# A change to a kernel

A Trainium2 kernel in Tile for eight cores. Each change is traced through the code before it is run; then its result is given, and at the end why.

## The inputs

The reference program's inputs, by name, type and shape, before any split over the cores:

~~~text
L0_attn_a_x: bfloat16 [2, 2048, 256]
L0_attn_a_w_qkv: bfloat16 [256, 768]
L0_attn_a_w_out: bfloat16 [256, 256]
L0_attn_a_pos_bias: bfloat16 [44, 16]
L0_attn_a_scale_embed: bfloat16 [44, 16]
L0_attn_a_if_gain: bfloat16 [16]
L0_attn_b_Wqkv: bfloat16 [256, 768]
L0_attn_b_Wo: bfloat16 [256, 256]
L0_ffn_W1: bfloat16 [8, 1024, 256]
L0_ffn_b1: bfloat16 [8, 1024]
L0_ffn_W2: bfloat16 [8, 256, 1024]
L0_ffn_b2: bfloat16 [8, 256]
~~~

## The kernel

This version passes the check below.

~~~python
import numpy as np
import ml_dtypes
import concourse.bass as bass
from concourse import mybir
BF = mybir.dt.bfloat16
F32 = mybir.dt.float32
AF = mybir.ActivationFunctionType
ALU = mybir.AluOpType
GROUP = [list(range(8))]
DIAG = [128, 96, 384]
EPS = 1e-5
LO, HI = 1e-26, 1e26
def input_shard_spec():
    w = ("core_a", "core_b", "hbm")
    return {
        "L0_ffn_W1": (w, None, None),
        "L0_ffn_b1": (w, None),
        "L0_ffn_W2": (w, None, None),
        "L0_ffn_b2": (w, None),
    }
def _consts():
    p = np.arange(128)
    c = {}
    c["ident"] = np.eye(128)
    e = np.arange(16)
    c["hmask"] = np.concatenate([p[:, None] // 16 + 8 * ct == e[None, :] for ct in range(2)], 1).astype(float)
    gs = np.zeros((128, 128))
    gm = np.zeros((128, 2))
    for h in range(16):
        gs[h, p // 16 == h % 8] = 1.0
        gm[h, h // 8] = 1.0
    c["gsel"] = gs
    c["gmask"] = gm
    return c
BANKS = [[0, 1, 2], [3, 4, 10], [5, 6, 7], [8, 9]]
def _rope():
    inv = 1.0 / 10000.0 ** (np.arange(0, 16, 2, dtype=np.float32) / 16)
    fr = np.outer(np.arange(2048, dtype=np.float32), inv)
    emb = np.concatenate([fr, fr], -1)
    e = np.arange(128) % 16
    tab = np.stack([np.cos(emb).T[e], np.sin(emb).T[e]], 1)
    return tab.reshape(128, 2, 4, 512).transpose(2, 0, 1, 3)
def kernel(tc, ins, outs):
    nc = tc.nc
    bf = ml_dtypes.bfloat16
    cdict = _consts()
    offs, n = {}, 0
    for k, v in cdict.items():
        offs[k] = (n, n + v.shape[1])
        n += v.shape[1]
    cb_dram = nc.inline_tensor(np.concatenate(list(cdict.values()), 1).astype(bf), name="cbf")
    rope_dram = nc.inline_tensor(_rope().astype(bf), name="crope")
    indc = np.zeros((11, 4, 3))
    for b, gs in enumerate(BANKS):
        for u, g in enumerate(gs):
            indc[g, b, u] = 1.0
    ind_dram = nc.inline_tensor(indc.astype(bf), name="cind")
    fl = np.ones((8, 128, 2), np.float32)
    for r in (0, 4):
        fl[r, :, 0] = 0.0
        fl[r, :96, 1] = 0.0
    flag_dram = nc.inline_tensor(fl, name="cflag")
    deltas = list(range(41)) + DIAG
    tt = np.arange(512).reshape(4, 128).T
    neg_dram = nc.inline_tensor(np.where(tt[:, :, None] < np.array(deltas), -1e30, 0.0).astype(np.float32), name="cneg")
    x_d = ins["L0_attn_a_x"].rearrange("b t c -> (b t) c")
    out_d = outs[0].rearrange("b t c -> (b t) c")
    pid = nc.sync.partition_id()
    pidv = nc.vector.partition_id()
    with tc.sbuf_pool(name="per", bufs=1) as per, tc.sbuf_pool(name="wk", bufs=2) as wk, \
            tc.psum_pool(name="psm", bufs=1) as psm, \
            tc.tile_pool(name="dr", bufs=1, space=bass.MemoryType.DRAM) as dr:
        cnt = [0]
        state = {"mm": [6, 7, 0, 1], "i": 0}
        def bank(b, shape, dt=F32):
            cnt[0] += 1
            return psm.tile(shape, dt, name=f"ps{cnt[0]}", offset=2048 * b)
        def mm(shape, dt=F32):
            l = state["mm"]
            state["i"] += 1
            return bank(l[state["i"] % len(l)], shape, dt)
        def AP(t, dims):
            return bass.AP(tensor=t.tensor, offset=t.offset, ap=[list(t.ap[0])] + dims)
        xb = per.tile([128, 7, 256], BF, name="xb")
        hs = nc.s_assert_within((pid * 512 + 3712) & 4095, 0, 3712,
                                skip_runtime_bounds_check_because="a multiple of 512 plus 128, modulo 4096, is at most 3712")
        nc.sync.dma_start(out=xb[:, 0:3, :], in_=x_d[bass.ds(hs, 384), :].rearrange("(n p) c -> p n c", p=128))
        x_own = x_d[bass.ds(pid * 512, 512), :].rearrange("(n p) c -> p n c", p=128)
        nc.sync.dma_start(out=xb[:, 3:4, :], in_=x_own[:, 0:1, :])
        nc.sync.dma_start(out=xb[:, 4:7, :], in_=x_own[:, 1:4, :])
        flg = per.tile([128, 2], F32, name="flg")
        nc.sync.dma_start(out=flg[:], in_=flag_dram[bass.ds(pid, 1), :, :].rearrange("o p c -> (o p) c"))
        cb = per.tile([128, n], BF, name="cb")
        nc.scalar.dma_start(out=cb[:], in_=cb_dram[:, :])
        wa = per.tile([128, 2, 768], BF, name="wa")
        nc.scalar.dma_start(out=wa[:], in_=ins["L0_attn_a_w_qkv"].rearrange("(k p) n -> p k n", p=128))
        sem_in = per.tile([44, 16], BF, name="sem_in")
        nc.scalar.dma_start(out=sem_in[:], in_=ins["L0_attn_a_scale_embed"][:, :])
        warm = per.tile([1, 1], F32, name="warm")
        nc.vector.memset(warm[:], 0.0)
        nc.scalar.activation(warm[:], warm[:], AF.Exp)
        pbx = per.tile([11, 4, 32], BF, name="pbx")
        nc.vector.memset(pbx[:], 0.0)
        pb_d = ins["L0_attn_a_pos_bias"]
        for par in range(2):
            nc.sync.dma_start(out=pbx[5 * par:5 * par + 5, :, 0:16], in_=pb_d[0:40, :].rearrange("(g j u) h -> u g j h", g=5, u=2)[par])
        nc.sync.dma_start(out=pbx[10:11, :, 0:16], in_=pb_d[40:44, :].rearrange("(o j) h -> o j h", o=1))
        ind = per.tile([11, 4, 3], BF, name="ind")
        nc.sync.dma_start(out=ind[:], in_=ind_dram[:, :, :])
        gain = per.tile([16, 1], BF, name="gain")
        nc.sync.dma_start(out=gain[:], in_=ins["L0_attn_a_if_gain"].rearrange("(a b) -> a b", b=1))
        z = wk.tile([128, 2688], BF, name="Ph", bufs=3)
        nc.gpsimd.memset(z[:], 0.0)
        Dm = [dr.tile([128, 2688], BF, name=f"Dm{i}") for i in range(4)]
        Dh = dr.tile([40, 1280], BF, name="Dh")
        nc.sync.dma_start(out=Dh[:, :], in_=z[0:40, 0:1280])
        nc.sync.dma_start(out=Dm[0][:, :], in_=z[:])
        w12 = wk.tile([128, 2, 2048], BF, name="every")
        w1 = w12[:, 0, :].rearrange("p (a b) -> p a b", a=8)
        w2 = w12[:, 1, :].rearrange("p (a b) -> p a b", a=2)
        nc.sync.dma_start(out=w1, in_=ins["L0_ffn_W1"].rearrange("g (k p) n -> p (g k) n", p=128))
        nc.sync.dma_start(out=w2, in_=ins["L0_ffn_W2"].rearrange("g (k p) n -> p (g k) n", p=128))
        wo_raw = per.tile([128, 2, 256], BF, name="wo_raw")
        nc.sync.dma_start(out=wo_raw[:], in_=ins["L0_attn_a_w_out"].rearrange("(k p) n -> p k n", p=128))
        b1n = per.tile([8, 128], BF, name="b1n")
        nc.sync.dma_start(out=b1n[:], in_=ins["L0_ffn_b1"].rearrange("g (k p) -> (g k) p", p=128))
        b2 = per.tile([1, 256], BF, name="b2")
        nc.sync.dma_start(out=b2[:], in_=ins["L0_ffn_b2"][:, :])
        wbq = per.tile([128, 2, 768], BF, name="wbq")
        nc.sync.dma_start(out=wbq[:], in_=ins["L0_attn_b_Wqkv"].rearrange("(k p) n -> p k n", p=128))
        tabs = per.tile([128, 2, 512], BF, name="tabs")
        nc.sync.dma_start(out=tabs[:], in_=rope_dram[bass.ds(pid & 3, 1), :, :, :].rearrange("o p s t -> (o p) s t"))
        wob = per.tile([128, 2, 256], BF, name="wob")
        nc.sync.dma_start(out=wob[:], in_=ins["L0_attn_b_Wo"].rearrange("(k p) n -> p k n", p=128))
        for i in range(1, 4):
            nc.sync.dma_start(out=Dm[i][:, :], in_=z[:])
        def C(k):
            return cb[:, offs[k][0]:offs[k][1]]
        ident = C("ident")
        nhalf = per.tile([128, 8], F32, name="nhalf")
        nc.vector.memset(nhalf[:], -0.5)
        ones1 = per.tile([1, 168], BF, name="ones1")
        nc.vector.memset(ones1[:], 1.0)
        zrow = per.tile([1, 272], BF, name="zrow")
        nc.vector.memset(zrow[:], 0.0)
        onec = per.tile([128, 1], BF, name="onec")
        nc.vector.memset(onec[:], 1.0)
        kT = per.tile([128, 2, 896], BF, name="kT")
        qe = per.tile([128, 2, 600], BF, name="qe")
        qo = per.tile([128, 2, 600], BF, name="qo")
        for t_ in (qe, qo):
            nc.vector.memset(t_[:, :, 0:40], 0.0)
            nc.vector.memset(t_[:, :, 548:600], 0.0)
        VB = [per.tile([128, 4, 16, 17], BF, name=f"VB{c}") for c in range(4)]
        V = per.tile([128, 12, 16, 17], BF, name="V")
        nc.gpsimd.memset(V[:, :, :, 16:17], 1.0)
        for c in range(4):
            nc.gpsimd.memset(VB[c][:, :, :, 16:17], 1.0)
        recs = per.tile([128, 8, 16], F32, name="recs")
        hmf = per.tile([128, 8], F32, name="hmf")
        nc.gpsimd.tensor_copy(hmf[:], C("hmask")[:, 0:8])
        okt = per.tile([128, 8, 16], BF, name="okt")
        x2 = per.tile([128, 4, 256], F32, name="x2")
        M = per.tile([128, 2, 256], BF, name="M")
        bM = per.tile([1, 256], BF, name="bM")
        woa = per.tile([128, 2, 256], BF, name="woa")
        def ln_stats(xs, nb, nm):
            st = wk.tile([128, nb, 6], F32, name="st" + nm)
            mv = wk.tile([128, nb, 2], F32, name="mv" + nm)
            for b in range(nb):
                nc.vector.bn_stats(st[:, b, :], xs(b))
            for b in range(nb):
                nc.vector.bn_aggr(mv[:, b, :], st[:, b, :])
            ve = wk.tile([128, nb], F32, name="ve" + nm)
            nc.vector.tensor_scalar(ve[:], mv[:, :, 1], EPS, None, op0=ALU.add)
            return mv, ve
        def rstd(ve, nb, nm):
            rs = wk.tile([128, nb], F32, name="rs" + nm)
            nc.gpsimd.tensor_tensor(rs[:], ve[:], nhalf[:, 0:nb], op=ALU.pow)
            return rs
        def copy(act, dst, src):
            (nc.scalar.copy if act else nc.vector.tensor_copy)(dst, src)
        xT = per.tile([128, 2, 896], BF, name="xT")
        lnA = {}
        def stats_a(bl, nm):
            mv, ve = ln_stats(lambda b: xb[:, bl[b], :], len(bl), nm)
            rs = rstd(ve, len(bl), nm)
            for i, b in enumerate(bl):
                lnA[b] = (mv[:, i, 0:1], rs[:, i:i + 1])
        def norm_a(bl):
            tps = []
            for b, act in bl:
                xn = wk.tile([128, 256], BF, name="xna", bufs=4)
                nc.vector.tensor_scalar(xn[:], xb[:, b, :], *lnA[b], op0=ALU.subtract, op1=ALU.mult)
                tp = mm([128, 2, 128], BF)
                for k in range(2):
                    nc.tensor.transpose(tp[:, k, :], xn[:, 128 * k:128 * k + 128], ident)
                if act:
                    nc.scalar.copy(xT[:, :, 128 * b:128 * b + 128], tp[:])
                else:
                    tps.append((b, tp))
            for b, tp in tps:
                nc.vector.tensor_copy(xT[:, :, 128 * b:128 * b + 128], tp[:])
        def qproj(ct, a, b):
            ps = mm([128, 512])
            for k in range(2):
                nc.tensor.matmul(ps[:, 0:b - a], lhsT=wa[:, k, 128 * ct:128 * ct + 128], rhs=xT[:, k, 384 + a:384 + b], start=(k == 0), stop=(k == 1))
            copy(a > 0, qe[:, ct, 40 + a:40 + b], ps[:, 0:b - a])
            return lambda: nc.scalar.copy(qo[:, ct, 39 + a:39 + b], ps[:, 0:b - a])
        def kproj(ct, a, b, parts):
            ps = mm([128, 512])
            for k in range(2):
                nc.tensor.matmul(ps[:, 0:b - a], lhsT=wa[:, k, 256 + 128 * ct:384 + 128 * ct], rhs=xT[:, k, a:b], start=(k == 0), stop=(k == 1))
            return [lambda u=u, v=v: nc.scalar.copy(kT[:, ct, u:v], ps[:, u - a:v - a]) for (u, v) in parts]
        def vproj(b):
            a, nt = (128 * b, 128) if b < 7 else ((384 - 96 + 128 * (b - 7), 128) if b < 11 else (344, 40))
            ps = mm([128, 256])
            for k in range(2):
                nc.tensor.matmul(ps[0:nt, :], lhsT=xT[:, k, a:a + nt], rhs=wa[:, k, 512:768], start=(k == 0), stop=(k == 1))
            src = ps[0:nt, :].rearrange("p (h d) -> p h d", d=16)
            if b in (0, 1, 2, 7, 11):
                f = 1 if b == 7 else 0
                nc.scalar.activation(V[0:nt, b, :, 0:16], src, AF.Copy, scale=flg[0:nt, f:f + 1])
            else:
                nc.scalar.copy(V[0:nt, b, :, 0:16], src)
        wse = per.tile([128, 2, 44, 32], BF, name="wse")
        nc.gpsimd.memset(wse[:, :, :, 16:32], 0.0)
        def prep_wse():
            sprep = per.tile([44, 8, 16], BF, name="sprep")
            nc.gpsimd.tensor_copy(sprep[:], AP(sem_in[:], [[0, 8], [1, 16]]))
            seps = mm([128, 64])
            nc.tensor.matmul(seps[:, 0:44], lhsT=sprep[:].rearrange("p a b -> p (a b)"), rhs=ident[0:44, 0:44], start=True, stop=True)
            sew = per.tile([128, 44], F32, name="sew")
            def scale():
                nc.vector.tensor_scalar(sew[:], seps[:, 0:44], 1.0, 0.25, op0=ALU.add, op1=ALU.mult)
            def rest():
                for ct in range(2):
                    nc.gpsimd.tensor_tensor(wse[:, ct, :, 0:16], AP(C("hmask")[:, 16 * ct:16 * ct + 16], [[0, 44], [1, 16]]), AP(sew[:], [[1, 44], [0, 16]]), op=ALU.mult)
                for b in (0, 1, 2, 7, 11):
                    f = 1 if b == 7 else 0
                    nc.gpsimd.tensor_scalar(V[:, b, :, 16], V[:, b, :, 16], flg[:, f:f + 1], None, op0=ALU.mult)
            return scale, rest
        def prep_ffn():
            w2T = wk.tile([128, 8, 256], BF, name="w2T", bufs=1)
            for o8 in range(8):
                tp = mm([128, 2, 128], BF)
                for k in range(2):
                    nc.tensor.transpose(tp[:, k, :], w2[:, k, 128 * o8:128 * o8 + 128], ident)
                nc.scalar.copy(w2T[:, o8, :].rearrange("p (a b) -> p a b", a=2), tp[:])
            b1p = mm([128, 8], BF)
            nc.tensor.transpose(b1p[:], b1n[:], ident[0:8, 0:8])
            b1T = per.tile([128, 8], BF, name="b1T")
            nc.scalar.copy(b1T[:], b1p[:])
            yield
            for k in range(2):
                ps = mm([128, 256])
                for o8 in range(8):
                    nc.tensor.matmul(ps[:], lhsT=w1[:, o8, 128 * k:128 * k + 128], rhs=w2T[:, o8, :], start=(o8 == 0), stop=(o8 == 7))
                nc.scalar.copy(M[:, k, :], ps[:])
                yield
            ps = mm([1, 256])
            for o8 in range(8):
                nc.tensor.matmul(ps[:], lhsT=b1T[:, o8:o8 + 1], rhs=w2T[:, o8, :], start=(o8 == 0), stop=False)
                if o8 == 3:
                    yield
            nc.tensor.matmul(ps[:], lhsT=ident[0:1, 0:1], rhs=b2[:], start=False, stop=True)
            nc.scalar.copy(bM[:], ps[:])
        def prep_woa():
            gps = mm([128, 2])
            nc.tensor.matmul(gps[:], lhsT=C("gsel")[0:16, :], rhs=grhs[:], start=True, stop=True)
            gv = per.tile([128, 2], F32, name="gv")
            nc.scalar.copy(gv[:], gps[:])
            for k in range(2):
                nc.scalar.activation(woa[:, k, :], wo_raw[:, k, :], AF.Copy, scale=gv[:, k:k + 1])
        bMb = per.tile([128, 256], F32, name="bMb")
        def prep_bmb():
            ps = mm([128, 256])
            nc.tensor.matmul(ps[:], lhsT=ones1[:, 0:128], rhs=bM[:], start=True, stop=True)
            nc.scalar.copy(bMb[:], ps[:])
        wrot = per.tile([128, 2, 2, 16, 16], BF, name="wrot")
        grhs = per.tile([16, 2], BF, name="grhs")
        def prep_gain():
            gf = per.tile([16, 1], F32, name="gf")
            nc.gpsimd.tensor_copy(gf[:], gain[:])
            nc.gpsimd.tensor_scalar(grhs[:], C("gmask")[0:16, :], gf[:, 0:1], None, op0=ALU.mult)
        def prep_wrot():
            for k in range(2):
                src = wbq[:, k, 0:512].rearrange("p (w h d) -> p w h d", d=16, w=2)
                nc.gpsimd.tensor_scalar(wrot[:, k, :, :, 0:8], src[:, :, :, 8:16], -1.0, None, op0=ALU.mult)
                nc.gpsimd.tensor_copy(wrot[:, k, :, :, 8:16], src[:, :, :, 0:8])
        Phs, prods, pts = {}, {}, {}
        Phh = per.tile([40, 80, 16], BF, name="Phh")
        def products(i, ct, fine=False):
            n0 = 168 if i == 0 else 128
            s_lo = -40 if i == 0 else 128 * i
            d = n0 - 128
            prod = wk.tile([128, 44, 168], BF, name="prod", bufs=3)
            prods[i, ct] = prod
            kd = kT[:, ct, 384 + 128 * i - 128:384 + 128 * i]
            qd = qe[:, ct, 40 + 128 * i:168 + 128 * i]
            if d:
                nc.gpsimd.memset(prod[:, 41:44, 0:d], 0.0)
            nc.gpsimd.tensor_tensor(prod[:, 41:43, d:n0], AP(qd, [[0, 2], [1, 128]]), AP(kd, [[32, 2], [1, 128]]), op=ALU.mult)
            nc.gpsimd.tensor_tensor(prod[:, 43, d:n0], qd, kT[:, ct, 128 * i:128 + 128 * i], op=ALU.mult)
            for par in range(2):
                ns = 21 - par
                qs = (qe, qo)[par][:, ct, s_lo + 40:s_lo + 40 + n0]
                kk = kT[:, ct, 384 + s_lo:384 + s_lo + n0]
                pieces = [(nc.vector, 0, 8), (nc.vector, 8, ns)]
                if ct == 1 and par == 1:
                    pieces = [(nc.gpsimd, 16, 20), (nc.vector, 0, 8), (nc.vector, 8, 16)]
                if fine:
                    pieces = [(e, j, min(j + 4, b_)) for (e, a_, b_) in pieces for j in range(a_, b_, 4)]
                for (eng, j0, j1) in pieces:
                    eng.tensor_tensor(prod[:, par + 2 * j0:par + 2 * j1 - 1:2, 0:n0],
                                      bass.AP(tensor=qs.tensor, offset=qs.offset + 2 * j0, ap=[list(qs.ap[0]), [2, j1 - j0], [1, n0]]),
                                      AP(kk, [[0, j1 - j0], [1, n0]]), op=ALU.mult)
                    if eng is nc.vector:
                        yield
        SLOTS = [[8 * g + 2 * j for j in range(4)] for g in range(5)] + [[8 * g + 2 * j + 1 for j in range(4)] for g in range(5)] + [[40, 41, 42, 43]]
        scs, pTs = {}, {}
        def scores(i, ct):
            n0 = 168 if i == 0 else 128
            if ct == 0:
                scs[i] = [bank(2 + b, [128, 3, 168]) for b in range(4)]
                pTs[i] = wk.tile([128, 11, 168], BF, name="pT", bufs=1)
                for b in range(4):
                    nc.tensor.matmul(scs[i][b][:, :, 0:n0], lhsT=pbx[:].rearrange("g a b -> g (a b)"), rhs=AP(ind[:, b, :], [[1, 3], [0, n0]]), start=True, stop=False, skip_group_check=True)
            for b, gs in enumerate(BANKS):
                for u, g in enumerate(gs):
                    for j, sl in enumerate(SLOTS[g]):
                        nc.tensor.matmul(scs[i][b][32 * j:32 * j + 16, u, 0:n0], lhsT=wse[:, ct, sl, 0:16], rhs=prods[i, ct][:, sl, 0:n0],
                                         start=False, stop=(ct == 1), skip_group_check=True, tile_position=(0, 32 * j))
                if ct == 1:
                    for u, g in enumerate(gs):
                        if u == 0 and g != gs[-1] and gs[1] == g + 1:
                            m = 3 if gs[-1] == g + 2 else 2
                            nc.scalar.activation(pTs[i][:, g:g + m, 0:n0], scs[i][b][:, 0:m, 0:n0], AF.Exp)
                        elif g == 10:
                            nc.scalar.activation(pTs[i][:, g, 0:n0], scs[i][b][:, u, 0:n0], AF.Exp)
                if b == 1:
                    yield
        pbc = per.tile([128, 11], F32, name="pbc")
        def prep_pbc():
            ps = mm([128, 16], BF)
            nc.tensor.transpose(ps[:, 0:11], pbx[:].rearrange("g a b -> g (a b)"), ident[0:11, 0:11])
            nc.scalar.copy(pbc[:], ps[:, 0:11])
        def scores_seq(i, bks, per_step):
            pTs[i] = wk.tile([128, 11, 168], BF, name="pT", bufs=1)
            k = 0
            for b, gs in enumerate(BANKS):
                sc = bank(bks[b], [128, 3, 168])
                for u, g in enumerate(gs):
                    for ct in range(2):
                        for j, sl in enumerate(SLOTS[g]):
                            nc.tensor.matmul(sc[32 * j:32 * j + 32, u, 0:128], lhsT=wse[:, ct, sl, :], rhs=prods[i, ct][:, sl, 0:128],
                                             start=(ct == 0), stop=(ct == 1), skip_group_check=True, tile_position=(0, 32 * j))
                    nc.scalar.activation(pTs[i][:, g, 0:128], sc[:, u, 0:128], AF.Exp, bias=pbc[:, g:g + 1])
                    k += 1
                    if k % per_step == 0:
                        yield
        def to_keys(i, bks=(0, 1), act=True):
            jobs = [("m", 40 if i == 0 else 0, 128, bks)]
            if i == 0:
                jobs.append(("h", 0, 40, (6, 7)))
            todo = []
            for (nm, lo, nt, bb) in jobs:
                pts[i, nm] = pt = wk.tile([nt, 704], BF, name="pt" + nm, bufs=2 if nm == "m" else 1)
                tp = [bank(b_, [128, 8, 4, 32], BF) for b_ in bb]
                for u, gs in enumerate(([0, 1, 2, 3, 4, 10], [5, 6, 7, 8, 9])):
                    for v, g in enumerate(gs):
                        nc.tensor.transpose(tp[u][0:nt, v].rearrange("p a b -> p (a b)"), pTs[i][:, g, lo:lo + nt], ident)
                copy(act, AP(pt[:], [[128, 5], [32, 4], [1, 16]]), tp[0][0:nt, 0:5, :, 0:16])
                copy(act, AP(pt[:, 640:704], [[16, 4], [1, 16]]), tp[0][0:nt, 5, :, 0:16])
                copy(act, AP(pt[:, 16:704], [[128, 5], [32, 4], [1, 16]]), tp[1][0:nt, 0:5, :, 0:16])
                hold = Phh
                if nm == "m":
                    hold = Phs[i] = wk.tile([128, 168, 16], BF, name="Ph", bufs=3)
                todo.append((Dm[i][:, :] if nm == "m" else Dh[:, :], 2688 if nm == "m" else 1280, pt, nt, hold))
            for (dram, pitch, pt, nt, hold) in todo:
                sk = bass.AP(tensor=dram.tensor, offset=dram.offset, ap=[[pitch + 16, nt], [1, 656]])
                nc.sync.dma_start(out=sk, in_=pt[0:nt, 0:656])
            for (dram, pitch, pt, nt, hold) in todo:
                nc.sync.dma_start(out=hold[:].rearrange("p t h -> p (t h)"), in_=dram)
        xg = per.tile([128, 4, 2, 128], BF, name="xg")
        def attn_out(src, wo, xres, xdst, nm, bk, act, ok=None):
            rec = recs[:, ok] if ok is not None else wk.tile([128, 16], F32, name="rec" + nm)[:]
            nc.vector.reciprocal(rec, src[:, :, 16])
            at = wk.tile([128, 16, 16], BF, name="at")
            nc.vector.tensor_tensor(at[:], src[:, :, 0:16], AP(rec, [[1, 16], [0, 16]]), op=ALU.mult)
            yield
            tp = bank(bk, [128, 2, 128], BF)
            for k in range(2):
                nc.tensor.transpose(tp[:, k, :], at[:, 8 * k:8 * k + 8, :].rearrange("p a b -> p (a b)"), ident)
            aT = wk.tile([128, 2, 128], BF, name="aT")
            copy(act and nm == "B", aT[:], tp[:])
            yield
            ps = bank(bk, [128, 256])
            for k in range(2):
                nc.tensor.matmul(ps[:], lhsT=aT[:, k, :], rhs=wo[:, k, :], start=(k == 0), stop=(k == 1))
            nc.vector.tensor_tensor(xdst, ps[:], xres, op=ALU.add)
        def ffn_blk(x, dst, nm, bk, act):
            mv, ve = ln_stats(lambda b: x, 1, nm)
            xc = wk.tile([128, 256], BF, name="xc")
            nc.vector.tensor_scalar(xc[:], x, mv[:, 0, 0:1], None, op0=ALU.subtract)
            rs = rstd(ve, 1, nm)
            yield
            x1b = wk.tile([128, 256], F32, name="xb")
            nc.gpsimd.tensor_tensor(x1b[:], x, bMb[:], op=ALU.add)
            tp = bank(bk, [128, 2, 128], BF)
            for k in range(2):
                nc.tensor.transpose(tp[:, k, :], xc[:, 128 * k:128 * k + 128], ident)
            xT_ = wk.tile([128, 2, 128], BF, name="fT")
            copy(act, xT_[:], tp[:])
            yield
            ps = bank(bk, [128, 256])
            for k in range(2):
                nc.tensor.matmul(ps[:], lhsT=xT_[:, k, :], rhs=M[:, k, :], start=(k == 0), stop=(k == 1))
            nc.vector.scalar_tensor_tensor(out=dst, in0=ps[:], scalar=rs[:, 0:1], in1=x1b[:], op0=ALU.mult, op1=ALU.add)
        QM = per.tile([128, 4, 2, 8, 128], BF, name="QM")
        KT = [per.tile([128, 4, 2, 128], BF, name=f"KT{c}") for c in range(4)]
        acc = [per.tile([128, 16, 17], F32, name=f"acc{q}") for q in range(2)]
        accd = set()
        arrived = {}
        def gather(dst, src):
            with tc.collective(replica_groups=GROUP, shared_outs=[dst[:]], sems=1) as cc:
                (recv,) = cc.sems
                cc.remote_dma_broadcast_einops(dst[:], src, remote_sem=recv, repeat="R p f -> S p R f")
                cc.wait_inc(recv, 16, acquire=[dst[:]])
        def rope_mm(c, w, bk):
            ps = bank(bk, [128, 2, 2, 128])
            for ct in range(2):
                for k in range(2):
                    o_ = 256 * w + 128 * ct
                    nc.tensor.matmul(ps[:, 0, ct, :], lhsT=wbq[:, k, o_:o_ + 128], rhs=xg[:, c, k, :], start=(k == 0), stop=(k == 1))
                for k in range(2):
                    nc.tensor.matmul(ps[:, 1, ct, :], lhsT=wrot[:, k, w, 8 * ct:8 * ct + 8, :].rearrange("p a b -> p (a b)"),
                                     rhs=xg[:, c, k, :], start=(k == 0), stop=(k == 1))
            return ps
        def rope_ew(c, ps, dst):
            m_ = wk.tile([128, 2, 2, 128], BF, name="ropem")
            for s in range(2):
                nc.vector.tensor_tensor(m_[:, s], ps[:, s], AP(tabs[:, s, 128 * c:128 * c + 128], [[0, 2], [1, 128]]), op=ALU.mult)
            nc.vector.tensor_tensor(dst, m_[:, 0], m_[:, 1], op=ALU.add)
        def chain(i):
            bk = 6 + i % 2
            Wd = wk.tile([128, 3, 16, 17], BF, name="Wd")
            for di in range(3):
                vb = {0: 2, 1: 7, 2: 0}[di] + i
                pp_ = pts[i, "m"][:, 656 + 16 * di:672 + 16 * di]
                nc.gpsimd.tensor_tensor(Wd[:, di], V[:, vb], AP(pp_, [[1, 16], [0, 17]]), op=ALU.mult)
            yield
            o = bank(bk, [128, 16, 17])
            of = o[:].rearrange("p h e -> p (h e)")
            for di in range(3):
                nc.tensor.matmul(of, lhsT=ident, rhs=Wd[:, di].rearrange("p h e -> p (h e)"), start=(di == 0), stop=False, skip_group_check=True)
            yield
            for h in range(16):
                if i == 0:
                    nc.tensor.matmul(o[0:40, h, :], lhsT=Phh[:, 40:80, h], rhs=V[0:40, 11, h, :], start=False, stop=False, skip_group_check=True)
                else:
                    nc.tensor.matmul(o[0:40, h, :], lhsT=Phs[i - 1][:, 128:168, h], rhs=V[:, 2 + i, h, :], start=False, stop=False, skip_group_check=True)
            yield
            for h in range(16):
                nc.tensor.matmul(o[:, h, :], lhsT=Phs[i][:, 0:128, h], rhs=V[:, 3 + i, h, :], start=False, stop=(h == 15), skip_group_check=True)
                if h == 7 and i >= 2:
                    yield
            yield
            yield from post(i, o, i)
        def post(i, o, ok=None):
            bk = 6 + i % 2
            act = i <= 1
            yield from attn_out(o, woa, xb[:, 3 + i, :], x2[:, i, :], "A", bk, act, ok)
            yield from ffn_blk(x2[:, i, :], x2[:, i, :], "f", bk, act)
            mv, ve = ln_stats(lambda b: x2[:, i, :], 1, "g")
            rs = rstd(ve, 1, "g")
            yield
            xn = wk.tile([128, 256], BF, name="xng")
            nc.vector.tensor_scalar(xn[:], x2[:, i, :], mv[:, 0, 0:1], rs[:, 0:1], op0=ALU.subtract, op1=ALU.mult)
            yield
            tp = bank(bk, [128, 2, 128], BF)
            for k in range(2):
                nc.tensor.transpose(tp[:, k, :], xn[:, 128 * k:128 * k + 128], ident)
            copy(act, xg[:, i], tp[:])
            yield
            kv = wk.tile([128, 512], BF, name="kv")
            every = wk.tile([128, 8, 512], BF, name="every")
            psv = bank(bk if i else 0, [128, 256])
            if i == 0:
                ps = rope_mm(i, 1, bk)
            for k in range(2):
                nc.tensor.matmul(psv[:], lhsT=xg[:, i, k, :], rhs=wbq[:, k, 512:768], start=(k == 0), stop=(k == 1))
            if i:
                copy(act, kv[:, 256:512], psv[:])
                yield
                ps = rope_mm(i, 1, bk)
            rope_ew(i, ps, kv[:, 0:256].rearrange("p (a b) -> p a b", a=2))
            if i == 0:
                copy(act, kv[:, 256:512], psv[:])
            arrived[i] = every
            gather(every, kv[:])
            if i:
                sides.append(later(i))
            yield
            ps = rope_mm(i, 0, bk)
            qr = wk.tile([128, 2, 128], BF, name="qr")
            rope_ew(i, ps, qr[:])
            if i:
                sides.append(masks(i, qr))
            else:
                run(masks(i, qr))
        def masks(i, qr):
            for hh in range(8):
                (nc.vector if i < 2 else nc.gpsimd).tensor_scalar(QM[:, i, :, hh, :], qr[:], hmf[:, hh:hh + 1], None, op0=ALU.mult)
                if i and hh % 2:
                    yield
        sides = []
        def wait_tile(n_):
            while tile_no[0] < n_:
                yield
        def later(c):
            yield from wait_tile(max(tile_no[0], 1) + 4)
            unpack(c)
        base = nc.s_assert_within(pidv & 4, 0, 4, skip_runtime_bounds_check_because="only bit 2 is kept")
        def unpack(c, parts=(0, 1)):
            if 0 in parts:
                nc.vector.tensor_copy(KT[c][:].rearrange("p s a t -> p s (a t)"), arrived[c][:, bass.ds(base, 4), 0:256])
            if 1 in parts:
                nc.vector.tensor_copy(VB[c][:, :, :, 0:16], arrived[c][:, bass.ds(base, 4), 256:512].rearrange("p s (h d) -> p s h d", d=16))
        tile_no = [0]
        bg = []
        def stream(passes):
            tiles = []
            for n_, (q, ks, last) in enumerate(passes):
                tl = [(c, ct, gp, sp) for c in ks for ct in range(2) for gp in range(2) for sp in range(2)]
                ps_ = {"q": q, "bank": 4 + n_ % 2, "last": last}
                tiles += [(ps_, t, j == 0, j == len(tl) - 1) for j, t in enumerate(tl)]
            pend = []
            def flush(ps_, t, first, last, pt):
                c, ct, gp, sp = t
                q = ps_["q"]
                if first:
                    ps_["O"] = bank(ps_["bank"], [128, 16, 17])
                    nc.tensor.matmul(ps_["O"][:].rearrange("p h e -> p (h e)"), lhsT=ones1[:, 0:128], rhs=zrow[:], start=True, stop=False, skip_group_check=True)
                O = ps_["O"]
                for s in range(2):
                    for hh in range(4):
                        h = 8 * ct + 4 * gp + hh
                        nc.tensor.matmul(O[:, h, :], lhsT=pt[:, s, hh, :], rhs=VB[c][:, 2 * sp + s, h, :],
                                         start=False, stop=(last and s + hh == 4), skip_group_check=True)
                if last:
                    if q in accd:
                        nc.vector.tensor_tensor(acc[q][:], O[:], acc[q][:], op=ALU.add)
                    elif not ps_["last"]:
                        nc.vector.tensor_copy(acc[q][:], O[:])
                        accd.add(q)
                    if ps_["last"]:
                        bg.append(tail(q, src=acc[q] if q in accd else O))
            for (ps_, t, first, last) in tiles:
                c, ct, gp, sp = t
                st = bank(2 * (tile_no[0] % 2), [128, 2, 4, 128])
                tile_no[0] += 1
                for s in range(2):
                    nc.tensor.matmul(st[:, s], lhsT=KT[c][:, 2 * sp + s, ct, :], rhs=QM[:, ps_["q"], ct, 4 * gp:4 * gp + 4, :], start=True, stop=True)
                pt = wk.tile([128, 2, 4, 128], BF, name="pb", bufs=4)
                nc.scalar.activation(pt[:], st[:], AF.Exp, scale=0.25)
                pend.append((ps_, t, first, last, pt))
                if len(pend) > 2:
                    flush(*pend.pop(0))
                yield
            while pend:
                flush(*pend.pop(0))
        def tail(q, fast=True, src=None):
            bk = 6 + q % 2
            act = q == 3
            x3 = wk.tile([128, 256], F32, name="x3")
            yield from attn_out(src or acc[q % 2], wob, x2[:, q, :], x3[:], "B", bk, act, 4 + q if fast else None)
            w = 258 if fast and q == 3 else 256
            fin = wk.tile([128, 258], BF, name="fin")
            if w > 256:
                nc.gpsimd.memset(fin[:, 256:258], 0.0)
                cl = wk.tile([128, 8, 16], F32, name="cl", bufs=1)
                nc.vector.tensor_scalar(cl[:], recs[:], LO, HI, op0=ALU.max, op1=ALU.min)
                nc.vector.tensor_tensor(okt[:], cl[:], recs[:], op=ALU.is_equal)
                nc.vector.tensor_reduce(fin[:, 256:257], okt[:].rearrange("p a b -> p (a b)"), mybir.AxisListType.X, ALU.min)
            yield from ffn_blk(x3[:], fin[:, 0:256], "t", bk, act)
            ev = wk.tile([128, 8, w], BF, name="every")
            gather(ev, fin[:, 0:w])
            yield
            if w > 256:
                arrived["ok"] = ev
            nc.sync.dma_start(out=out_d[:, :].rearrange("(r i p) c -> i p r c", r=8, p=128)[q], in_=ev[:, :, 0:256])
        def shifted_a(i, Vd, pbrow, neg):
            sc = bank(0, [128, 2, 512])
            for b in range(2):
                nc.tensor.matmul(sc[:, b, 0:352], lhsT=ones1[:, 0:128], rhs=pbrow[:, 352 * b:352 * b + 352], start=True, stop=False, skip_group_check=True)
            for ct in range(2):
                for sl, dl in enumerate(deltas):
                    pr = wk.tile([128, 256], BF, name="xng")
                    k0 = 384 + 128 * i - dl
                    nc.vector.tensor_tensor(pr[:, 0:128], qe[:, ct, 40 + 128 * i:168 + 128 * i], kT[:, ct, k0:k0 + 128], op=ALU.mult)
                    c0 = 16 * (sl % 22)
                    nc.tensor.matmul(sc[:, sl // 22, c0:c0 + 16], lhsT=pr[:, 0:128], rhs=wse[:, ct, sl, 0:16], start=False, stop=(ct == 1), skip_group_check=True)
            ss = wk.tile([128, 44, 16], F32, name="prod", bufs=3)
            for b in range(2):
                nc.vector.tensor_tensor(ss[:, 22 * b:22 * b + 22], sc[:, b, 0:352].rearrange("p (s h) -> p s h", h=16),
                                        AP(neg[:, i, 22 * b:22 * b + 22], [[1, 22], [0, 16]]), op=ALU.add)
            mx = wk.tile([128, 16], F32, name="recA")
            nc.vector.tensor_reduce(mx[:], ss[:].rearrange("p s h -> p h s"), mybir.AxisListType.X, ALU.max)
            nc.vector.tensor_tensor(ss[:], ss[:], AP(mx[:], [[0, 44], [1, 16]]), op=ALU.subtract)
            nc.scalar.activation(ss[:], ss[:], AF.Exp)
            o = wk.tile([128, 16, 17], F32, name="every")
            for sl, dl in enumerate(deltas):
                vs = wk.tile([128, 16, 17], BF, name="pb", bufs=4)
                r0 = 384 + 128 * i - dl
                nc.sync.dma_start(out=vs[:].rearrange("p h e -> p (h e)"), in_=Vd[r0:r0 + 128, :])
                pv = o if sl == 0 else wk.tile([128, 16, 17], F32, name="Wd")
                nc.vector.tensor_tensor(pv[:], vs[:], AP(ss[:, sl, :], [[1, 16], [0, 17]]), op=ALU.mult)
                if sl:
                    nc.vector.tensor_tensor(o[:], o[:], pv[:], op=ALU.add)
            return o
        def shifted_b(q):
            O = bank(4, [128, 16, 17])
            nc.tensor.matmul(O[:].rearrange("p h e -> p (h e)"), lhsT=ones1[:, 0:128], rhs=zrow[:], start=True, stop=False, skip_group_check=True)
            for h in range(16):
                ct = h // 8
                S = bank(0, [128, 4, 512])
                for c in range(4):
                    nc.tensor.matmul(S[:, c].rearrange("p (s t) -> p s t", s=4), lhsT=QM[:, q, ct, h % 8, :], rhs=KT[c][:, :, ct, :], start=True, stop=True)
                mx = wk.tile([128, 1], F32, name="mxB")
                nc.vector.tensor_reduce(mx[:], S[:].rearrange("p c t -> p (c t)"), mybir.AxisListType.X, ALU.max)
                nc.vector.tensor_scalar(mx[:], mx[:], -0.25, None, op0=ALU.mult)
                pq = wk.tile([128, 2048], BF, name="Ph", bufs=3)
                nc.scalar.activation(pq[:], S[:].rearrange("p c t -> p (c t)"), AF.Exp, bias=mx[:, 0:1], scale=0.25)
                pk = wk.tile([128, 16, 128], BF, name="Ph", bufs=3)
                for u in range(2):
                    tp = bank(5 + u, [128, 8, 128], BF)
                    for j in range(8):
                        nc.tensor.transpose(tp[:, j, :], pq[:, 1024 * u + 128 * j:1024 * u + 128 * j + 128], ident)
                    nc.vector.tensor_copy(pk[:, 8 * u:8 * u + 8, :], tp[:])
                for j in range(16):
                    nc.tensor.matmul(O[:, h, :], lhsT=pk[:, j, :], rhs=VB[j // 4][:, j % 4, h, :], start=False, stop=(j == 15), skip_group_check=True)
            nc.vector.tensor_copy(acc[q % 2][:], O[:])
        def shifted():
            Vd = dr.tile([896, 272], BF, name="Vd")
            nc.sync.dma_start(out=Vd[:, :].rearrange("(n p) c -> p n c", p=128), in_=V[:, 0:7].rearrange("p n h e -> p n (h e)"))
            neg = wk.tile([128, 4, 44], F32, name="Ph", bufs=3)
            nc.sync.dma_start(out=neg[:], in_=neg_dram[:, :, :])
            nf = wk.tile([128, 1], F32, name="mxB")
            nc.vector.tensor_scalar(nf[:], flg[:, 0:1], -1.0, 1.0, op0=ALU.mult, op1=ALU.add)
            nc.vector.tensor_scalar(neg[:], neg[:], nf[:, 0:1], None, op0=ALU.mult)
            pbrow = wk.tile([1, 704], BF, name="pT", bufs=1)
            nc.sync.dma_start(out=pbrow[:], in_=pb_d[:, :].rearrange("(o j) h -> o (j h)", o=1))
            for i in range(4):
                run(post(i, shifted_a(i, Vd, pbrow, neg)))
                unpack(i)
            for q in range(4):
                shifted_b(q)
                run(tail(q, False))
        def run(g, k=1000):
            for _ in range(k):
                if next(g, "end") == "end":
                    return False
            return True
        with tc.manual_schedule(engines={mybir.EngineType.PE, mybir.EngineType.Activation, mybir.EngineType.DVE,
                                         mybir.EngineType.Pool, mybir.EngineType.SP}):
            state["mm"] = [6, 7, 0, 1, 2, 3, 4]
            scale, rest = prep_wse()
            wps = bank(5, [128, 512])
            for _ in range(10):
                nc.tensor.matmul(wps[:], lhsT=z[:, 0:128], rhs=z[:, 0:512], start=True, stop=True)
            stats_a([2, 1, 0, 3, 4], "a")
            scale()
            stats_a([5, 6], "b")
            rest()
            norm_a([(3, True), (4, True), (2, True), (0, False), (1, True), (5, False), (6, True)])
            kqs = []
            for ct in range(2):
                kc = kproj(ct, 0, 512, [(256, 512), (0, 256)])
                kc[0]()
                qproj(ct, 0, 256)()
                kqs.append(kc[1])
            for f in kqs:
                f()
            run(products(0, 0))
            for b in (11, 3, 2, 7, 0):
                vproj(b)
            for ct in range(2):
                kproj(ct, 512, 896, [(512, 896)])[0]()
                qproj(ct, 256, 512)()
            state["mm"] = [6, 7, 0, 1]
            run(products(0, 1))
            prep_wrot()
            prep_gain()
            junk = wk.tile([128, 1], BF, name="junk", bufs=1)
            nc.vector.tensor_copy(junk[:], cb[:, bass.ds(base, 1)])
            def keep_warm(k, b=1):
                wps_ = bank(b, [128, 512])
                for _ in range(k):
                    nc.tensor.matmul(wps_[:], lhsT=ident, rhs=wa[:, 0, 0:512], start=True, stop=True)
            def keep_warm(k, b=1):
                wps_ = bank(b, [128, 512])
                for _ in range(k):
                    nc.tensor.matmul(wps_[:], lhsT=ident, rhs=wa[:, 0, 0:512], start=True, stop=True)
            run(scores(0, 0))
            pf = prep_ffn()
            run(pf, 1)
            prep_pbc()
            ch = [chain(i) for i in range(4)]
            run(products(1, 0))
            state["mm"] = [6, 7]
            run(scores(0, 1))
            to_keys(0)
            run(products(1, 1))
            run(ch[0], 1)
            run(scores(1, 0))
            run(pf, 1)
            prep_woa()
            run(scores(1, 1))
            to_keys(1)
            run(products(2, 0))
            run(products(2, 1))
            run(pf, 1)
            state["mm"] = [0, 1, 2, 3]
            p3, p31 = products(3, 0, True), products(3, 1, True)
            run(p3, 6)
            def go(*steps):
                for c in steps:
                    run(ch[c], 1)
            go(0, 0, 0, 0)
            for b in (4, 8, 1):
                vproj(b)
            go(1)
            run(p3, 2)
            go(0, 0)
            run(p3)
            run(pf)
            prep_bmb()
            go(0, 0)
            go(1, 1, 1)
            go(0, 1, 0, 1, 0, 1, 0)
            s2 = scores_seq(2, (2, 3, 4, 5), 6)
            run(s2, 1)
            go(1)
            run(s2)
            go(1)
            to_keys(2, (0, 1))
            unpack(0)
            state["mm"] = [2, 3, 4, 5]
            for b in (5, 9, 6, 10):
                vproj(b)
            go(2)
            keep_warm(6, 1)
            def third():
                yield from p31
                yield from scores_seq(3, (5, 5, 5, 5), 2)
                to_keys(3, (5, 5), False)
            sides.append(third())
            def main():
                yield from ch[1]
                yield from wait_tile(6)
                yield from ch[2]
                yield from wait_tile(24)
                yield from ch[3]
            bg.append(main())
            def pump():
                for lst in (bg, sides):
                    for g in lst[:1] if lst is bg else lst[:]:
                        if not run(g, 1):
                            lst.remove(g)
            for _ in stream([(0, [0, 1], False), (1, [0, 1, 2], False), (0, [2, 3], True), (1, [3], True),
                             (2, [0, 1, 2, 3], True), (3, [0, 1, 2, 3], True)]):
                pump()
            while bg or sides:
                pump()
            ps = bank(7, [1, 8])
            nc.tensor.matmul(ps[:], lhsT=onec[:], rhs=arrived["ok"][:, :, 256], start=True, stop=True)
            bad = per.tile([1, 1], mybir.dt.int32, name="bad")
            sm = per.tile([1, 1], F32, name="sm")
            nc.vector.tensor_reduce(sm[:], ps[:], mybir.AxisListType.X, ALU.add)
            nc.vector.tensor_scalar(bad[:], sm[:], 1023.5, None, op0=ALU.is_lt)
        rb = nc.values_load(bad[0:1, 0:1], min_val=0, max_val=1, skip_runtime_bounds_check_because="the result of a comparison")
        with tc.If(rb > 0):
            shifted()
~~~

## The check

Each version is built for the chip and then run in the instruction-level simulator with its race detector on. The run must end, and the outputs must be finite and agree with the reference within bounds. A version can fail by a data race, a semaphore race, a deadlock, NaN or inf, wrong values, a read of memory that it has not written, or a refusal by the build. The simulator fills memory that was never written with NaN and refuses most reads of bytes that still belong to an earlier tile. Tile gives a tile its slot at its first write; tiles of one tag take their slots in the order in which the code first writes them, while other ready work may be reordered; a deadlock over slots is found when the kernel is built. The race detector takes semaphore waits and drains, with what follows from them, as order. Queue order serves between TensorE's matmuls and transposes, except in the row-tile case below; on another engine it does not order a compute instruction's write after an earlier compute instruction's read, whatever the distance. It also counts as data races, when nothing orders them, two engines on one PSUM bank and 32-partition quadrant, reads included; two matmuls from different row tiles of one tiling mode into one bank and quadrant; and two Pool instructions in which different Q7 cores both read or both write the same 16 partitions, the cores being counted from each operand's start partition. A wait on an engine's compute instruction covers its earlier compute instructions. Most reads of SBUF or PSUM bytes last written under another tensor's name are refused, padding included.

## Change 1, to the kernel above

~~~diff
--- before.py
+++ after.py
@@ -223,8 +223,7 @@
                 nc.scalar.activation(V[0:nt, b, :, 0:16], src, AF.Copy, scale=flg[0:nt, f:f + 1])
             else:
                 nc.scalar.copy(V[0:nt, b, :, 0:16], src)
-        wse = per.tile([128, 2, 44, 32], BF, name="wse")
-        nc.gpsimd.memset(wse[:, :, :, 16:32], 0.0)
+        wse = per.tile([128, 2, 44, 16], BF, name="wse")
         def prep_wse():
             sprep = per.tile([44, 8, 16], BF, name="sprep")
             nc.gpsimd.tensor_copy(sprep[:], AP(sem_in[:], [[0, 8], [1, 16]]))
@@ -235,7 +234,7 @@
                 nc.vector.tensor_scalar(sew[:], seps[:, 0:44], 1.0, 0.25, op0=ALU.add, op1=ALU.mult)
             def rest():
                 for ct in range(2):
-                    nc.gpsimd.tensor_tensor(wse[:, ct, :, 0:16], AP(C("hmask")[:, 16 * ct:16 * ct + 16], [[0, 44], [1, 16]]), AP(sew[:], [[1, 44], [0, 16]]), op=ALU.mult)
+                    nc.gpsimd.tensor_tensor(wse[:, ct], AP(C("hmask")[:, 16 * ct:16 * ct + 16], [[0, 44], [1, 16]]), AP(sew[:], [[1, 44], [0, 16]]), op=ALU.mult)
                 for b in (0, 1, 2, 7, 11):
                     f = 1 if b == 7 else 0
                     nc.gpsimd.tensor_scalar(V[:, b, :, 16], V[:, b, :, 16], flg[:, f:f + 1], None, op0=ALU.mult)
@@ -329,7 +328,7 @@
             for b, gs in enumerate(BANKS):
                 for u, g in enumerate(gs):
                     for j, sl in enumerate(SLOTS[g]):
-                        nc.tensor.matmul(scs[i][b][32 * j:32 * j + 16, u, 0:n0], lhsT=wse[:, ct, sl, 0:16], rhs=prods[i, ct][:, sl, 0:n0],
+                        nc.tensor.matmul(scs[i][b][32 * j:32 * j + 16, u, 0:n0], lhsT=wse[:, ct, sl, :], rhs=prods[i, ct][:, sl, 0:n0],
                                          start=False, stop=(ct == 1), skip_group_check=True, tile_position=(0, 32 * j))
                 if ct == 1:
                     for u, g in enumerate(gs):
@@ -340,25 +339,23 @@
                             nc.scalar.activation(pTs[i][:, g, 0:n0], scs[i][b][:, u, 0:n0], AF.Exp)
                 if b == 1:
                     yield
-        pbc = per.tile([128, 11], F32, name="pbc")
-        def prep_pbc():
-            ps = mm([128, 16], BF)
-            nc.tensor.transpose(ps[:, 0:11], pbx[:].rearrange("g a b -> g (a b)"), ident[0:11, 0:11])
-            nc.scalar.copy(pbc[:], ps[:, 0:11])
-        def scores_seq(i, bks, per_step):
+        def scores_late(i):
             pTs[i] = wk.tile([128, 11, 168], BF, name="pT", bufs=1)
-            k = 0
             for b, gs in enumerate(BANKS):
-                sc = bank(bks[b], [128, 3, 168])
-                for u, g in enumerate(gs):
-                    for ct in range(2):
+                sc = bank(5, [128, 3, 168])
+                nc.tensor.matmul(sc[:, :, 0:128], lhsT=pbx[:].rearrange("g a b -> g (a b)"), rhs=AP(ind[:, b, :], [[1, 3], [0, 128]]), start=True, stop=False, skip_group_check=True)
+                for ct in range(2):
+                    for u, g in enumerate(gs):
                         for j, sl in enumerate(SLOTS[g]):
-                            nc.tensor.matmul(sc[32 * j:32 * j + 32, u, 0:128], lhsT=wse[:, ct, sl, :], rhs=prods[i, ct][:, sl, 0:128],
-                                             start=(ct == 0), stop=(ct == 1), skip_group_check=True, tile_position=(0, 32 * j))
-                    nc.scalar.activation(pTs[i][:, g, 0:128], sc[:, u, 0:128], AF.Exp, bias=pbc[:, g:g + 1])
-                    k += 1
-                    if k % per_step == 0:
+                            nc.tensor.matmul(sc[32 * j:32 * j + 16, u, 0:128], lhsT=wse[:, ct, sl, :], rhs=prods[i, ct][:, sl, 0:128],
+                                             start=False, stop=(ct == 1), skip_group_check=True, tile_position=(0, 32 * j))
+                    if ct == 0:
                         yield
+                m = 2 if gs[-1] == 10 else len(gs)
+                nc.scalar.activation(pTs[i][:, gs[0]:gs[0] + m, 0:128], sc[:, 0:m, 0:128], AF.Exp)
+                if m < len(gs):
+                    nc.scalar.activation(pTs[i][:, 10, 0:128], sc[:, m, 0:128], AF.Exp)
+                yield
         def to_keys(i, bks=(0, 1), act=True):
             jobs = [("m", 40 if i == 0 else 0, 128, bks)]
             if i == 0:
@@ -600,7 +597,7 @@
                     k0 = 384 + 128 * i - dl
                     nc.vector.tensor_tensor(pr[:, 0:128], qe[:, ct, 40 + 128 * i:168 + 128 * i], kT[:, ct, k0:k0 + 128], op=ALU.mult)
                     c0 = 16 * (sl % 22)
-                    nc.tensor.matmul(sc[:, sl // 22, c0:c0 + 16], lhsT=pr[:, 0:128], rhs=wse[:, ct, sl, 0:16], start=False, stop=(ct == 1), skip_group_check=True)
+                    nc.tensor.matmul(sc[:, sl // 22, c0:c0 + 16], lhsT=pr[:, 0:128], rhs=wse[:, ct, sl, :], start=False, stop=(ct == 1), skip_group_check=True)
             ss = wk.tile([128, 44, 16], F32, name="prod", bufs=3)
             for b in range(2):
                 nc.vector.tensor_tensor(ss[:, 22 * b:22 * b + 22], sc[:, b, 0:352].rearrange("p (s h) -> p s h", h=16),
@@ -705,7 +702,6 @@
             run(scores(0, 0))
             pf = prep_ffn()
             run(pf, 1)
-            prep_pbc()
             ch = [chain(i) for i in range(4)]
             run(products(1, 0))
             state["mm"] = [6, 7]
@@ -714,15 +710,14 @@
             run(products(1, 1))
             run(ch[0], 1)
             run(scores(1, 0))
-            run(pf, 1)
             prep_woa()
             run(scores(1, 1))
             to_keys(1)
             run(products(2, 0))
             run(products(2, 1))
-            run(pf, 1)
+            run(pf, 2)
             state["mm"] = [0, 1, 2, 3]
-            p3, p31 = products(3, 0, True), products(3, 1, True)
+            p3, p31 = products(3, 0, True), products(3, 1)
             run(p3, 6)
             def go(*steps):
                 for c in steps:
@@ -739,28 +734,28 @@
             go(0, 0)
             go(1, 1, 1)
             go(0, 1, 0, 1, 0, 1, 0)
-            s2 = scores_seq(2, (2, 3, 4, 5), 6)
+            s2 = scores(2, 0)
             run(s2, 1)
             go(1)
             run(s2)
             go(1)
+            run(scores(2, 1))
             to_keys(2, (0, 1))
             unpack(0)
             state["mm"] = [2, 3, 4, 5]
             for b in (5, 9, 6, 10):
                 vproj(b)
             go(2)
-            keep_warm(6, 1)
             def third():
                 yield from p31
-                yield from scores_seq(3, (5, 5, 5, 5), 2)
+                yield from scores_late(3)
                 to_keys(3, (5, 5), False)
             sides.append(third())
             def main():
                 yield from ch[1]
                 yield from wait_tile(6)
                 yield from ch[2]
-                yield from wait_tile(24)
+                yield from wait_tile(26)
                 yield from ch[3]
             bg.append(main())
             def pump():
~~~

### Trace

1. The hunks, in order.
 - `wse` goes from `[128, 2, 44, 32]` to `[128, 2, 44, 16]`; the Pool memset of columns 16:32 is removed.
 - `rest()` writes `wse[:, ct]` instead of `wse[:, ct, :, 0:16]`.
 - `scores` uses `wse[:, ct, sl, :]` as lhsT.
 - `pbc`, `prep_pbc` and `scores_seq` go. `scores_late` comes: bank 5, tag `pT`, reads `pbx`, `ind`, `wse`, `prods`.
 - `shifted_a` uses `wse[:, ct, sl, :]`.
 - The call of `prep_pbc()` goes, which is one `mm` less.
 - One `run(pf, 1)` is dropped and the later one becomes `run(pf, 2)`; `p31` loses `fine`.
 - Block 2 uses `scores(2, 0)` and `scores(2, 1)` on banks 2 to 5; `keep_warm(6, 1)` goes.
 - `third` uses `scores_late(3)`; `wait_tile(24)` becomes 26.

2. Shapes of `wse`. The Pool product has out `[128, 44, 16]`, in0 dims `[[0, 44], [1, 16]]` and in1 dims `[[1, 44], [0, 16]]`; they agree. All 2*44*16 elements are written, ct 0 and ct 1. Is there a reader left that wants 32 columns? The only one was `scores_seq`, with output `32 * j:32 * j + 32`, and it is gone. The three remaining readers get `[128, 16]` against 16 output partitions, or 16 columns in `shifted_a`. Closed; memory shrinks.

3. Unwritten PSUM rows. Matmuls in `scores_late` write only partitions 32j..32j+15, while the Exp reads all 128. Who writes 32j+16..32j+31? The first matmul has lhsT `pbx` as `[11, 128]`, output `sc[:, :, 0:128]`, `start=True`, so it covers 128 partitions by 3 by 128 columns. `pbx` is memset to 0 and DMA fills only `0:16`, so padding rows hold 0 and Exp gives 1, which `to_keys` does not copy (`0:16`). Columns 128:168 are written by nobody and read by nobody. For b=3, `ind[:, 3, 2]` is 0, so u=2 gets zeros, and m=2 skips it. Closed.

4. Accumulate bits. The Trainium skill's PSUM page says that a first matmul clears the bits over the whole bank and written quadrants, and that a later matmul without the flag adds where the bit is set. The bias matmul sets all columns read on all four quadrants; every later one has `start=False`, so it adds. No second start falls inside the open bank. The bias matmul uses K=11 rows from row 0, the others K=128 with `tile_position=(0, 32 * j)`: both begin at row 0, so there are no two different row tiles of one mode. Closed.

5. Exp groups. b=0: gs=[0,1,2], m=3, slots 0:3. b=1: gs[-1]==10, m=2, slots 3:5, then slot 10 from u=2. b=2: slots 5:8. b=3: m=2, slots 8:10. All eleven slots are written, from the matching u. The bias per group is `pbx[g, j, e]` selected by `ind[g, b, u]`, the same sum that `pbc` supplied. For block 2, `scores(2, 1)` has the same grouping: m=3, 2 plus 10, 3, 2. Values match.

6. `scores(2, ...)` keeps banks 2 to 5 open from `run(s2, 1)` to `run(scores(2, 1))`. Does anything between need those banks? The two `go(1)` calls run chain 1, whose banks are `6 + i % 2` = 7, and `psv` is `bank(bk if i else 0)` = 7. `unpack(0)`, `vproj(5, 9, 6, 10)` on [2,3,4,5] and `to_keys(2, (0, 1))` come after. `pTs[2]` is first written by the ct=1 Exps, after `to_keys(1)` read `pTs[1]`. No cycle.

7. The shift of `mm`. One call fewer moves the round robin by one. Could an open tile now sit on a bank handed out? Every `mm` tile after that point is copied out within the same step; the bM tile crosses a yield at `o8 == 3`, but plain `run(pf)` passes it without other work. `prep_ffn` yields after b1T, after M k=0, after M k=1: 1 + 2 runs reach the same place as 1 + 1 + 1 did. At `run(pf, 2)` the list is [6, 7] and chain 0 has done only its Wd step, so bank 6 is not held. M is ready before `go(0, ...)`. Closed.

8. Slots of `prod`, three. Order: (0,0),(0,1),(1,0),(1,1),(2,0),(2,1),(3,0),(3,1). (3,0) takes the slot of (1,1), read by `scores(1, 1)` earlier. (3,1) takes that of (2,0), whose reads end in `run(s2)`, before the stream. `p31` without `fine` has pieces 0:8, 8:21 and Pool 16:20, 0:8, 8:16, covering 21 and 20 slots. Closed.

9. Bank 5 in the stream. `third` takes 4 yields from `p31` (two per parity on Vector) and 8 from `scores_late`, so `to_keys(3, (5, 5), False)` falls at pump 13. The stream's pass 0 uses bank 4 and pass 1 bank 5. Pass 1 begins at tile 16 (16 tiles in pass 0) and is first flushed while tile 18 is processed, since `len(pend) > 2`. Pump 13 comes earlier. While `sc` is open across a yield, the rest uses 0 to 3, 4, 6 and 7. In `to_keys` two tiles share bank 5: TensorE waits for the Vector copies of the first, and these need only the first's transposes. Each `sc` of b=1..3 waits for the preceding Exps, which are earlier in code. No cycle.

10. The wait of 26. Chain 1 has had 9 of 14 runs (1+3+3+1+1); it ends at pump 5, with gather 1 at pump 4 and `unpack(1)` at pump 8, just before tile 8 reads KT[1]. Chain 2's run r falls at pump r+4: gather in run 14 at pump 18, `unpack(2)` at 22, used at tile 32. It ends at 19. Chain 3's run r is now at pump 25+r: gather at 39, end at 40. `later(3)` starts at 39 and waits for 43, so `unpack(3)` is at pump 43. Is KT[3] read before it is written? Pass 2 starts at tile 40 with c=2; c=3 starts at tile 48. 43 precedes 48. `pts[3, "m"]` exists since pump 13, before pump 26. `masks(3)` begins at 40 and is needed at tile 96.

11. Tag `every`, two slots: w12, every0, every1, every2, every3, ev. every2 (pump 18) needs `unpack(0)`, done before the stream; every3 (39) needs `unpack(1)` (8); the first ev needs `unpack(2)` (22). `Ph`: Phs[3] takes the slot of Phs[0], whose chain 1 reads came before the stream. Closed.

12. Removed `keep_warm` fed no reader. Pool loses one memset that nothing waited on except `wse` readers, and these now wait on the product in `rest()`.

13. Weighing: no fault was found. The riskiest new access is the Exp over all 128 partitions in `scores_late`, closed by the full-width bias matmul `sc[:, :, 0:128]` with `start=True`; next is KT[3], unpacked at pump 43 against its use at tile 48. The forecast is that the version passes.

Verdict before the run: it passes the check (chance of passing: 90 in 100).

### Result

The version passed the check.

## Why change 1 passed

A near version deadlocked:

~~~text
concourse.bass_interp.DeadlockException: Deadlock detected!
Tile ps116_1665 (needed by I-1667, InstMatmult from kernel.py::369) is waiting for a slot of tag 'offset=10240 bytes=2048 bufs=1 align_bytes=32' of pool 'psm' (bufs=1); all of that tag's slots are held by ps114_1640.
If the tiles on a line above must be live at the same time, raise bufs= for their tag or give some of them another tag.
If tiles on the same bytes must be live at the same time, give one of them other bytes, for example with offset= or a larger ring window.
Core 0, ins I-1668, InstMatmult from kernel.py::369 deadlocked waiting for instruction I-1667, InstMatmult from kernel.py::369 to start in instruction I-1668
[cut]
~~~

From that version to this one:

~~~diff
--- before.py
+++ after.py
@@ -718,5 +718,5 @@
             run(pf, 2)
             state["mm"] = [0, 1, 2, 3]
-            p3, p31 = products(3, 0, True), products(3, 1, True)
+            p3, p31 = products(3, 0, True), products(3, 1)
             run(p3, 6)
             def go(*steps):
~~~

The tightest place is PSUM bank 5 (offset 10240), a single slot. `scores_late` and `to_keys(3, (5, 5), False)` use it, and so does stream pass 1 through `"bank": 4 + n_ % 2`. Pass 1 starts at tile 16 (from 0). `len(pend) > 2` makes its O first written during tile 18, before pump 19. O keeps the slot until the `last` flush, whose matmuls come much later on TensorE.

`p31 = products(3, 1)` yields four times and `scores_late` eight, so `to_keys` runs at pump 13, before O opens.

With `True`, the pieces split by four give 6 + 4 = 10 yields, so `to_keys` falls at pump 19. Its transpose then needs bank 5 from an O that only later TensorE matmuls finish. The message fits: a tile of that slot waits for `ps114_1640`, and I-1668 waits for I-1667. Line 369 is the transpose in `to_keys`, and counting the `bank` calls in written order makes ps114 this O and ps116 the first `tp`. Chain 2's last step, `ps = rope_mm(i, 0, bk)`, takes the one number between.

The deciding rule is that one slot stays held until its tile's last access, while `manual_schedule` keeps TensorE in written order; the slot part comes from the message, the order from the code. The build finds the cycle, so nothing reaches a chip.

The trace in hindsight. The forecast was right. Step 9 decided it: 4 + 8 yields put `to_keys` at pump 13, and pass 1's O opens in tile 18, which precedes pump 19. Recounting steps 6 to 11 gives the same values: chain 1 has had nine of 14 runs, chain 2's run r is at pump r+4 because `go(2)` had already taken its first, and KT[3] is unpacked at pump 43 against tile 48. Step 13 ranks the Exp and KT[3] as riskiest; the near version's run shows that the bank 5 margin was the one at stake: five pumps to spare, since pump 18 is the last before O opens, and the near version's six more yields overran it. The result settles the doubts about `every`, `prod` and the bank 2 to 5 windows for the simulator only.

To carry over. When a background generator shares a single-slot PSUM bank with a foreground accumulation, count the generator's yields against the step at which the accumulation first writes that bank, and recount whenever a piece size changes.
